# A change to a kernel

A Trainium2 kernel in Tile for eight cores. Each change is traced through the code before it is run; then its result is given, and at the end why.

## The inputs

From the reference program:

~~~python
kernel_name = 'mk_xattn_ffn_d1_seqx_r4_f7fc60'
~~~

The reference program's inputs, by name, type and shape, before any split over the cores:

~~~text
x: bfloat16 [4, 1024, 256]
ctx_768: bfloat16 [4, 154, 192]
L0_xattn_Wq: bfloat16 [256, 1024]
L0_xattn_Wk: bfloat16 [192, 1024]
L0_xattn_Wv: bfloat16 [192, 1024]
L0_xattn_Wo: bfloat16 [1024, 256]
L0_xattn_bo: bfloat16 [256]
L0_ffn_w_gate: bfloat16 [704, 256]
L0_ffn_w_up: bfloat16 [704, 256]
L0_ffn_w_down: bfloat16 [256, 704]
~~~

## The kernel

This version passes the check below. Lines that stand in the diff are not repeated here, as marked.

~~~python
from concourse import mybir
import concourse.bass as bass
from concourse.masks import make_identity
F32 = mybir.dt.float32
BF = mybir.dt.bfloat16
U16 = mybir.dt.uint16
I32 = mybir.dt.int32
U32 = mybir.dt.uint32
ALU = mybir.AluOpType
ACT = mybir.ActivationFunctionType
AX = mybir.AxisListType
GROUP = [list(range(8))]
def input_shard_spec():
    eight = ("core_a", "core_b", "hbm")
    return {
        "x": (("core_a", "core_b"), "hbm", None),
        "ctx_768": (("core_a", "core_b"), None, None),
        "L0_ffn_w_gate": (eight, None),
        "L0_ffn_w_up": (eight, None),
        "L0_ffn_w_down": (eight, None),
    }
def kernel(tc, ins, outs):
    nc = tc.nc
    out = outs[0]
    x, ctx = ins["x"], ins["ctx_768"]
    Wq, Wk, Wv = ins["L0_xattn_Wq"], ins["L0_xattn_Wk"], ins["L0_xattn_Wv"]
    Wo, bo = ins["L0_xattn_Wo"], ins["L0_xattn_bo"]
    wg, wu, wd = ins["L0_ffn_w_gate"], ins["L0_ffn_w_up"], ins["L0_ffn_w_down"]
    T, MR = 4, 26
    E = mybir.EngineType
    dve, act = nc.vector.tensor_copy, nc.scalar.copy
    EPS = 1e-5
    def bcast(ap, n):
# ... lines 34 to 41 stand in the diff
        ctx_a = cp.tile([128, 192], BF, name="ctx_a")
        ctx_b = cp.tile([MR, 192], BF, name="ctx_b")
        wk_sb = cp.tile([96, 2, 1024], BF, name="wk_sb")
        wq_sb = cp.tile([128, 2, 1024], BF, name="wq_sb")
# ... lines 46 to 116 stand in the diff
        def make_ctxT():
            tp = pf.tile([128, 2, 256], BF, name="ff")
            for k in range(2):
                nc.tensor.transpose(tp[0:96, k, 0:128], ctx_a[:, k * 96:(k + 1) * 96], ident[:])
                nc.tensor.transpose(tp[0:96, k, 128:154], ctx_b[:, k * 96:(k + 1) * 96], ident[0:MR, 0:MR])
            nc.scalar.copy(ctxT[:], tp[0:96, :, 0:154])
# ... lines 123 to 202 stand in the diff
            for i in range(2):
                c = q2 * 2 + i
                for k in range(2):
                    nc.tensor.matmul(pq[:, i, :], lhsT=wq_sb[:, k, c * 128:(c + 1) * 128], rhs=xnT[:, k, n0:n0 + 256],
                                     start=(k == 0), stop=(k == 1))
            eng(qTs[hh][:, q2 * 2:q2 * 2 + 2, :], pq[:])
        def dots(hh, g):
            qT, etM = qTs[hh], etMs[hh]
            c = 2 * g
            pdd = [pd.tile([128, 2, 256], F32, name="dd") for _ in range(2)]
            for u in range(2):
                for i in range(2):
                    nc.tensor.matmul(pdd[i][:, u, :], lhsT=kT[64 * i:64 * (i + 1), c + u, :],
                                     rhs=qT[64 * i:64 * (i + 1), c + u, :], start=True, stop=True)
            for i in range(2):
                nc.scalar.activation(etM[:, 2 * c + i:2 * c + i + 3:2, :], pdd[i][:], ACT.Exp, scale=0.125)
        def dots_rem(hh, g2):
            pr = pd.tile([128, 2, 256], F32, name="dd")
            for gi in range(2):
                for i in range(2):
                    c = g2 * 4 + gi * 2 + i
                    nc.tensor.matmul(pr[64 * i:64 * (i + 1), gi, :], lhsT=kR[:, c, :], rhs=qTs[hh][:, c, :], start=True, stop=True)
            nc.scalar.activation(etRs[hh][:, g2 * 2:g2 * 2 + 2, :], pr[:], ACT.Exp, scale=0.125)
        def av(hh, g):
            pas = []
            for t in range(2):
                ts = slice(t * 128, (t + 1) * 128)
                pa = pqa.tile([128, 260], F32, name="qa")
                nc.tensor.matmul(pa[:], lhsT=etRs[hh][:, g, ts], rhs=vR[:, g].rearrange("p j d -> p (j d)"),
                                 start=True, stop=False, skip_group_check=True)
                for j in range(4):
                    h = 4 * g + j
# ... lines 235 to 267 stand in the diff
            yield
            nc.vector.tensor_tensor(n[:], n[:], m[:], op=ALU.add)
            yield
            nc.vector.tensor_tensor(n[:], n[:], m[:], op=ALU.subtract)
            yield
            nc.vector.tensor_tensor(v(dst), v(n[:]), bj(sb[:]), op=ALU.mult)
            yield
        w_all = cp.tile([128, 8, 544], BF, name="w_all")
        w_q = cp.tile([128, 704], BF, name="w_q")
        wb = wt[:].rearrange("p (b j) -> p b j", j=16)
        w_s = cp.tile([128, 44], F32, name="w_s")
        w_r = cp.tile([128, 44], F32, name="w_r")
        w_n = cp.tile([128, 704], F32, name="w_n")
        w_m = cp.tile([128, 704], F32, name="w_m")
        def wquant1():
            w_amax = cp.tile([128, 44], F32, name="w_amax")
            nc.vector.tensor_reduce(out=w_amax[:], in_=wb, axis=AX.X, op=ALU.max, apply_absolute_value=True)
            yield
            nc.vector.tensor_scalar(w_s[:], w_amax[:], 1.0 / 6.0, 1e-12, op0=ALU.mult, op1=ALU.max)
            yield
            nc.vector.reciprocal(w_r[:], w_s[:])
            yield
            nc.vector.tensor_scalar(w_r[:], w_r[:], 1.0 - 2.0 ** -22, None, op0=ALU.mult)
            nc.gpsimd.tensor_tensor(w_n[:].rearrange("p (b j) -> p b j", j=16), wb, bcast(w_r[:], 16), op=ALU.mult)
            yield
        def wquant2():
            nc.vector.tensor_scalar(w_m[:].bitcast(U32), w_n[:].bitcast(U32), 0x7F800000, None, op0=ALU.bitwise_and)
            yield
            nc.vector.tensor_scalar(w_m[:], w_m[:], 1.0, 1.5 * 2.0 ** 22, op0=ALU.max, op1=ALU.mult)
            nc.gpsimd.tensor_tensor(w_n[:], w_n[:], w_m[:], op=ALU.add)
            nc.gpsimd.tensor_tensor(w_n[:], w_n[:], w_m[:], op=ALU.subtract)
            yield
        def wquant3():
            nc.vector.tensor_tensor(
                w_q[0:88, 0:512].rearrange("p (w j b) -> p w b j", w=2, j=16),
                w_n[0:88, 0:512].rearrange("p (w b j) -> p w b j", w=2, j=16),
                bcast(w_s[0:88, 0:32].rearrange("p (w b) -> p w b", w=2), 16), op=ALU.mult)
            nc.vector.tensor_tensor(
                w_q[96:128, :].rearrange("p (j b) -> p b j", j=16),
                w_n[96:128, :].rearrange("p (b j) -> p b j", j=16),
                bcast(w_s[96:128, :], 16), op=ALU.mult)
        def wshare():
            tp = pf.tile([128, 544], BF, name="ff")
            for i in range(4):
                nc.tensor.transpose(tp[:, i * 88:(i + 1) * 88], w_q[0:88, i * 128:(i + 1) * 128], ident[0:88, 0:88])
            for i in range(6):
                w = 128 if i < 5 else 64
                nc.tensor.transpose(tp[0:w, 352 + i * 32:352 + (i + 1) * 32], w_q[96:128, i * 128:i * 128 + w],
                                    ident[96:128, 96:128])
            nc.vector.tensor_copy(w_mine[:, 0:512], tp[:, 0:512])
            nc.vector.tensor_copy(w_mine[0:64, 512:544], tp[0:64, 512:544])
# ... lines 319 to 412 stand in the diff
                for g in list(gens):
                    if next(g, gens) is gens:
                        gens.remove(g)
        def step(g, n=1):
# ... lines 417 to 506 stand in the diff
~~~

## The check

Each version is built for the chip and then run in the instruction-level simulator with its race detector on. The run must end, and the outputs must be finite and agree with the reference within bounds. A version can fail by a data race, a semaphore race, a deadlock, NaN or inf, wrong values, a read of memory that it has not written, or a refusal by the build. The simulator fills memory that was never written with NaN and refuses most reads of bytes that still belong to an earlier tile. Tile gives a tile its slot at its first write; tiles of one tag take their slots in the order in which the code first writes them, while other ready work may be reordered; a deadlock over slots is found when the kernel is built. The race detector takes semaphore waits and drains, with what follows from them, as order. Queue order serves between TensorE's matmuls and transposes, except in the row-tile case below; on another engine it does not order a compute instruction's write after an earlier compute instruction's read, whatever the distance. It also counts as data races, when nothing orders them, two engines on one PSUM bank and 32-partition quadrant, reads included; two matmuls from different row tiles of one tiling mode into one bank and quadrant; and two Pool instructions in which different Q7 cores both read or both write the same 16 partitions, the cores being counted from each operand's start partition. A wait on an engine's compute instruction covers its earlier compute instructions. Most reads of SBUF or PSUM bytes last written under another tensor's name are refused, padding included.

## Change 1, to the kernel above

~~~diff
--- before.py
+++ after.py
@@ -34,8 +34,9 @@
         return ap.unsqueeze(len(ap.shape)).broadcast_to(list(ap.shape) + [n])
     with tc.sbuf_pool(name="const", bufs=1) as cp, tc.sbuf_pool(name="work", bufs=2) as wp, \
             tc.tile_pool(name="pd", bufs=3, space=bass.MemoryType.PSUM) as pd, \
-            tc.tile_pool(name="pq", bufs=3, space=bass.MemoryType.PSUM) as pqa, \
+            tc.tile_pool(name="pq", bufs=2, space=bass.MemoryType.PSUM) as pqa, \
             tc.tile_pool(name="pf", bufs=2, space=bass.MemoryType.PSUM) as pf, \
+            tc.tile_pool(name="pw", bufs=1, space=bass.MemoryType.PSUM) as pw_, \
             nc.allow_low_precision("bf16 working precision"):
         x_sb = cp.tile([128, T, 256], BF, name="x_sb")
         xv = x[0].rearrange("(t p) c -> p t c", p=128)
@@ -46,71 +47,73 @@
         wv_sb = cp.tile([96, 2, 1024], BF, name="wv_sb")
         wo_sb = cp.tile([128, 8, 256], BF, name="wo_sb")
         wt = cp.tile([128, 704], BF, name="wt")
-        bo_sb = cp.tile([128, 256], BF, name="bo_sb")
+        bo_sb = cp.tile([1, 256], BF, name="bo_sb")
+        junk = cp.tile([128, 512], BF, name="junk")
+        nc.vector.memset(junk[:], 0.0)
+        nc.vector.memset(wt[64:128, :], 0.0)
+        nc.vector.memset(wt[0:64, 512:704], 0.0)
         nc.sync.dma_start(out=x_sb[:, 0:2], in_=xv[:, 0:2])
         nc.scalar.dma_start(out=ctx_a[:], in_=ctx[0, 0:128, :])
-        nc.gpsimd.dma_start(out=ctx_b[:], in_=ctx[0, 128:154, :])
+        nc.scalar.dma_start(out=ctx_b[:], in_=ctx[0, 128:154, :])
         nc.scalar.dma_start(out=wk_sb[:], in_=Wk.rearrange("(k p) d -> p k d", p=96))
         nc.sync.dma_start(out=wq_sb[:], in_=Wq.rearrange("(k p) d -> p k d", p=128))
         nc.sync.dma_start(out=x_sb[:, 2:4], in_=xv[:, 2:4])
-        nc.vector.memset(wt[64:128, :], 0.0)
-        nc.vector.memset(wt[0:64, 512:704], 0.0)
-        nc.gpsimd.dma_start(out=wt[0:88, 0:256], in_=wg[:, :])
-        nc.gpsimd.dma_start(out=wt[0:88, 256:512], in_=wu[:, :])
-        nc.gpsimd.dma_start(out=wt[96:128, :], in_=wd[:, :])
+        nc.sync.dma_start(out=wt[0:88, 0:256], in_=wg[:, :])
+        nc.sync.dma_start(out=wt[0:88, 256:512], in_=wu[:, :])
+        nc.sync.dma_start(out=wt[96:128, :], in_=wd[:, :])
         nc.sync.dma_start(out=wv_sb[:], in_=Wv.rearrange("(k p) d -> p k d", p=96))
         nc.sync.dma_start(out=wo_sb[:], in_=Wo.rearrange("(k p) d -> p k d", p=128))
-        nc.gpsimd.dma_start(out=bo_sb[:], in_=bo[:].unsqueeze(0).broadcast_to([128, 256]))
+        nc.sync.dma_start(out=bo_sb[:], in_=bo[:].unsqueeze(0))
         ident = cp.tile([128, 128], BF, name="ident")
+        make_identity(nc, ident[:])
         mhalf = cp.tile([128, 1], F32, name="mhalf")
-        junk = cp.tile([128, 512], BF, name="junk")
         kR = cp.tile([128, 8, 64], BF, name="kR")
         ctxR = cp.tile([96, 2, 4, 32], BF, name="ctxR")
         vM = cp.tile([128, 16, 65], BF, name="vM")
         vR = cp.tile([128, 4, 4, 65], BF, name="vR")
         w_mine = cp.tile([128, 544], BF, name="w_mine")
-        nc.vector.memset(junk[:], 0.0)
+        ones = cp.tile([128, 128], BF, name="ones")
         nc.vector.memset(mhalf[:], -0.5)
-        make_identity(nc, ident[:])
+        nc.vector.memset(kR[:], 0.0)
         nc.vector.memset(ctxR[:], 0.0)
-        nc.vector.memset(kR[:], 0.0)
-        nc.vector.memset(vR[:], 0.0)
+        nc.gpsimd.memset(w_mine[64:128, 512:544], 0.0)
+        nc.gpsimd.memset(vR[:], 0.0)
         nc.gpsimd.memset(vM[:, :, 64:65], 1.0)
         for j in range(4):
             nc.gpsimd.memset(vR[32 * j:32 * j + MR, :, j, 64:65], 1.0)
-        nc.vector.memset(w_mine[:], 0.0)
-        pj = pd.tile([128, 512], F32, name="dd")
-        for _ in range(7):
-            nc.tensor.matmul(pj[:], lhsT=junk[:, 0:128], rhs=junk[:], start=True, stop=True)
-        def rstd_of(mv, n, name):
-            ve = wp.tile([128, n], F32, name=name + "_ve")
+        nc.gpsimd.memset(ones[:], 1.0)
+        pj = pw_.tile([128, 512], F32, name="pj")
+        def warm(n):
+            for _ in range(n):
+                nc.tensor.matmul(pj[:], lhsT=junk[:, 0:128], rhs=junk[:], start=True, stop=True)
+        def rstd_of(mv, rs, n):
+            ve = wp.tile([128, n], F32, name=f"ve{n}")
             nc.vector.tensor_scalar(ve[:], mv[:, :, 1], EPS, None, op0=ALU.add)
-            rs = wp.tile([128, n], F32, name=name + "_rs")
             nc.gpsimd.tensor_tensor(rs[:], ve[:], mhalf[:].broadcast_to([128, n]), op=ALU.pow)
-            return rs
         xnT = cp.tile([128, 2, 512], BF, name="xnT")
         ln1 = {}
         def ln1_stats(hh):
             mv = cp.tile([128, 2, 2], F32, name=f"mv1{hh}")
             st = cp.tile([128, 2, 6], F32, name=f"st1{hh}")
+            rs = cp.tile([128, 2], F32, name=f"rs1{hh}")
             for u in range(2):
                 nc.vector.bn_stats(st[:, u, :], x_sb[:, hh * 2 + u, :])
             for u in range(2):
                 nc.vector.bn_aggr(mv[:, u, :], st[:, u, :])
-            ln1[hh] = (mv, rstd_of(mv, 2, "ln1"))
+            rstd_of(mv, rs, 2)
+            ln1[hh] = [mv, rs]
         def ln1_apply(hh):
             mv, rs = ln1[hh]
-            xns = []
             for u in range(2):
-                t = hh * 2 + u
                 xn = wp.tile([128, 256], BF, name="xn")
-                nc.vector.tensor_scalar(xn[:], x_sb[:, t, :], mv[:, u, 0:1], rs[:, u:u + 1],
+                nc.vector.tensor_scalar(xn[:], x_sb[:, hh * 2 + u, :], mv[:, u, 0:1], rs[:, u:u + 1],
                                         op0=ALU.subtract, op1=ALU.mult)
-                xns.append(xn)
+                ln1[hh].append(xn)
+        def ln1_tr(hh):
             tp = pf.tile([128, 2, 2, 128], BF, name="ff")
             for u in range(2):
                 for k in range(2):
-                    nc.tensor.transpose(tp[:, k, u, :], xns[u][:, k * 128:(k + 1) * 128], ident[:])
+                    nc.tensor.transpose(tp[:, k, u, :], ln1[hh][2 + u][:, k * 128:(k + 1) * 128], ident[:])
             nc.vector.tensor_copy(xnT[:, :, hh * 256:(hh + 1) * 256], tp[:].rearrange("p k u n -> p k (u n)"))
         ctxT = cp.tile([96, 2, 154], BF, name="ctxT")
         kT = cp.tile([128, 8, 128], BF, name="kT")
@@ -123,80 +126,34 @@
         def make_ctxR():
             for k in range(2):
                 nc.vector.tensor_copy(ctxR[:, k, :, 0:MR], ctxT[:, k, 128:154].unsqueeze(1).broadcast_to([96, 4, MR]))
-        def make_k():
-            for c0 in range(0, 8, 2):
-                pk = pf.tile([128, 2, 256], F32, name="ff")
-                for c in (c0, c0 + 1):
-                    for k in range(2):
-                        nc.tensor.matmul(pk[:, c - c0, 0:154], lhsT=wk_sb[:, k, c * 128:(c + 1) * 128], rhs=ctxT[:, k, :],
-                                         start=(k == 0), stop=(k == 1))
-                nc.scalar.copy(kT[:, c0:c0 + 2, :], pk[:, :, 0:128])
-                nc.scalar.copy(kR[0:64, c0:c0 + 2, 0:MR], pk[0:64, :, 128:154])
-                nc.scalar.copy(kR[64:128, c0:c0 + 2, 32:32 + MR], pk[64:128, :, 128:154])
+        def make_k(g, pool, tag):
+            c0 = 2 * g
+            pk = pool.tile([128, 2, 256], F32, name=tag)
+            for c in (c0, c0 + 1):
+                for k in range(2):
+                    nc.tensor.matmul(pk[:, c - c0, 0:154], lhsT=wk_sb[:, k, c * 128:(c + 1) * 128], rhs=ctxT[:, k, :],
+                                     start=(k == 0), stop=(k == 1))
+            nc.scalar.copy(kT[:, c0:c0 + 2, :], pk[:, :, 0:128])
+            nc.vector.tensor_copy(kR[0:64, c0:c0 + 2, 0:MR], pk[0:64, :, 128:154])
+            nc.vector.tensor_copy(kR[64:128, c0:c0 + 2, 32:32 + MR], pk[64:128, :, 128:154])
         def make_v(hf):
             pv = pf.tile([128, 512], F32, name="ff")
             for k in range(2):
                 nc.tensor.matmul(pv[:], lhsT=ctxT[:, k, 0:128], rhs=wv_sb[:, k, hf * 512:(hf + 1) * 512],
                                  start=(k == 0), stop=(k == 1))
             nc.vector.tensor_copy(vM[:, hf * 8:(hf + 1) * 8, 0:64], pv[:].rearrange("p (h d) -> p h d", d=64))
-            pv = pf.tile([128, 512], F32, name="ff")
+            pv2 = pf.tile([128, 512], F32, name="ff")
             for k in range(2):
-                nc.tensor.matmul(pv[:], lhsT=ctxR[:, k].rearrange("p a b -> p (a b)"),
+                nc.tensor.matmul(pv2[:], lhsT=ctxR[:, k].rearrange("p j m -> p (j m)"),
                                  rhs=wv_sb[:, k, hf * 512:(hf + 1) * 512], start=(k == 0), stop=(k == 1))
-            pv4 = pv[:].rearrange("p (g j d) -> p g j d", g=2, j=4)
+            pv4 = pv2[:].rearrange("p (g j d) -> p g j d", g=2, j=4)
             for j in range(4):
                 nc.vector.tensor_copy(vR[32 * j:32 * (j + 1), hf * 2:hf * 2 + 2, j, 0:64], pv4[32 * j:32 * (j + 1), :, j, :])
         attn = cp.tile([128, T, 1024], BF, name="attn")
         qTs = [cp.tile([128, 8, 256], BF, name=f"qT{i}") for i in range(2)]
         etMs = [cp.tile([128, 16, 256], BF, name=f"etM{i}") for i in range(2)]
         etRs = [cp.tile([128, 4, 256], BF, name=f"etR{i}") for i in range(2)]
-        rall = [cp.tile([128, 2, 4, 4], F32, name=f"rall{i}") for i in range(2)]
-        ones = cp.tile([128, 1], BF, name="ones")
-        nc.gpsimd.memset(ones[:], 1.0)
-        def guard(hh):
-            rv = rall[hh][:].rearrange("p t g j -> p (t g j)")
-            ok = wp.tile([128, 32], F32, name="ok")
-            ok2 = wp.tile([128, 32], BF, name="ok2")
-            ok3 = wp.tile([128, 32], F32, name="ok3")
-            nc.gpsimd.tensor_scalar(ok[:], rv, 1e-30, None, op0=ALU.is_gt)
-            nc.gpsimd.tensor_scalar(ok3[:], rv, 1e30, None, op0=ALU.is_lt)
-            nc.gpsimd.tensor_tensor(ok2[:], ok[:], ok3[:], op=ALU.mult)
-            pc = pf.tile([1, 32], F32, name="ff")
-            nc.tensor.matmul(pc[:], lhsT=ones[:], rhs=ok2[:], start=True, stop=True)
-            cnt = cp.tile([1, 1], I32, name=f"cnt{hh}")
-            nc.vector.tensor_reduce(out=cnt[:], in_=pc[:], axis=AX.X, op=ALU.add)
-            return nc.values_load(cnt[:], engines=[E.PE, E.Activation, E.DVE], min_val=0, max_val=4096)
-        def fallback(hh):
-            for t in range(2):
-                ts = slice(t * 128, (t + 1) * 128)
-                for g in range(4):
-                    er = wp.tile([128, 4, 32], BF, name="er")
-                    nc.vector.memset(er[:], 0.0)
-                    for j in range(4):
-                        h = 4 * g + j
-                        i, c = h % 2, h // 2
-                        hp = slice(64 * i, 64 * (i + 1))
-                        pdd = pd.tile([128, 160], F32, name="dd")
-                        nc.tensor.matmul(pdd[:, 0:128], lhsT=qTs[hh][hp, c, ts], rhs=kT[hp, c, :], start=True, stop=True)
-                        nc.tensor.matmul(pdd[:, 128:160], lhsT=qTs[hh][hp, c, ts], rhs=kR[hp, c, 32 * i:32 * i + 32],
-                                         start=True, stop=True)
-                        mx = wp.tile([128, 1], F32, name="mx")
-                        nc.vector.tensor_reduce(out=mx[:], in_=pdd[:, 0:128 + MR], axis=AX.X, op=ALU.max)
-                        nc.vector.tensor_scalar(mx[:], mx[:], -0.125, None, op0=ALU.mult)
-                        em = wp.tile([128, 128], BF, name="em")
-                        nc.scalar.activation(em[:], pdd[:, 0:128], ACT.Exp, scale=0.125, bias=mx[:])
-                        nc.scalar.activation(er[:, j, 0:MR], pdd[:, 128:128 + MR], ACT.Exp, scale=0.125, bias=mx[:])
-                        tp = pf.tile([128, 128], BF, name="ff")
-                        nc.tensor.transpose(tp[:], em[:], ident[:])
-                        nc.vector.tensor_copy(etMs[hh][:, h, ts], tp[:])
-                    tp = pf.tile([128, 128], BF, name="ff")
-                    nc.tensor.transpose(tp[:], er[:].rearrange("p j m -> p (j m)"), ident[:])
-                    nc.vector.tensor_copy(etRs[hh][:, g, ts], tp[:])
-            for g in range(4):
-                av(hh, g)
-        def check_half(hh):
-            with tc.If(guard(hh) < 4096):
-                fallback(hh)
+        rall = cp.tile([128, T, 4, 4], F32, name="rall")
         def q_proj(hh, q2, eng):
             n0 = hh * 256
             pq = pqa.tile([128, 2, 256], F32, name="qa")
@@ -235,33 +192,71 @@
                     nc.tensor.matmul(pa[:, j * 65:(j + 1) * 65], lhsT=etMs[hh][:, h, ts], rhs=vM[:, h, :], start=False,
                                      stop=(j == 3), skip_group_check=True)
                 pas.append(pa[:].rearrange("p (j d) -> p j d", j=4))
-            rrs = []
             for t in range(2):
-                rr = rall[hh][:, t, g, :]
-                nc.vector.reciprocal(rr, pas[t][:, :, 64])
-                rrs.append(rr)
+                nc.vector.reciprocal(rall[:, 2 * hh + t, g, :], pas[t][:, :, 64])
             for t in range(2):
                 nc.vector.tensor_tensor(attn[:, hh * 2 + t, g * 256:(g + 1) * 256].rearrange("p (j d) -> p j d", j=4),
-                                        pas[t][:, :, 0:64], bcast(rrs[t], 64), op=ALU.mult)
-        def quant(dst, src, B, nm):
-            amax = wp.tile([128, B], F32, name=nm + "am")
-            nc.vector.tensor_reduce(out=amax[:], in_=src.rearrange("p (j b) -> p b j", j=16), axis=AX.X, op=ALU.max,
+                                        pas[t][:, :, 0:64], bcast(rall[:, 2 * hh + t, g, :], 64), op=ALU.mult)
+        def guard():
+            rv = rall[:].rearrange("p t g j -> p (t g j)")
+            ok = [wp.tile([128, 64], F32, name=f"ok{i}") for i in range(2)]
+            ok2 = wp.tile([128, 64], BF, name="ok2")
+            nc.gpsimd.tensor_scalar(ok[0][:], rv, 1e-30, None, op0=ALU.is_gt)
+            nc.gpsimd.tensor_scalar(ok[1][:], rv, 1e30, None, op0=ALU.is_lt)
+            nc.gpsimd.tensor_tensor(ok2[:], ok[0][:], ok[1][:], op=ALU.mult)
+            pc = pf.tile([1, 64], F32, name="ff")
+            nc.tensor.matmul(pc[:], lhsT=ones[:, 0:1], rhs=ok2[:], start=True, stop=True)
+            cnt = cp.tile([1, 1], I32, name="cnt")
+            nc.vector.tensor_reduce(out=cnt[:], in_=pc[:], axis=AX.X, op=ALU.add)
+            return cnt
+        def fallback(hh):
+            for t in range(2):
+                ts = slice(t * 128, (t + 1) * 128)
+                for g in range(4):
+                    er = wp.tile([128, 4, 32], BF, name="er")
+                    nc.vector.memset(er[:], 0.0)
+                    for j in range(4):
+                        h = 4 * g + j
+                        i, c = h % 2, h // 2
+                        hp = slice(64 * i, 64 * (i + 1))
+                        pdd = pd.tile([128, 160], F32, name="dd")
+                        nc.tensor.matmul(pdd[:, 0:128], lhsT=qTs[hh][hp, c, ts], rhs=kT[hp, c, :], start=True, stop=True)
+                        nc.tensor.matmul(pdd[:, 128:160], lhsT=qTs[hh][hp, c, ts], rhs=kR[hp, c, 32 * i:32 * i + 32],
+                                         start=True, stop=True)
+                        mx = wp.tile([128, 1], F32, name="mx")
+                        nc.vector.tensor_reduce(out=mx[:], in_=pdd[:, 0:128 + MR], axis=AX.X, op=ALU.max)
+                        nc.vector.tensor_scalar(mx[:], mx[:], -0.125, None, op0=ALU.mult)
+                        em = wp.tile([128, 128], BF, name="em")
+                        nc.scalar.activation(em[:], pdd[:, 0:128], ACT.Exp, scale=0.125, bias=mx[:])
+                        nc.scalar.activation(er[:, j, 0:MR], pdd[:, 128:128 + MR], ACT.Exp, scale=0.125, bias=mx[:])
+                        tp = pf.tile([128, 128], BF, name="ff")
+                        nc.tensor.transpose(tp[:], em[:], ident[:])
+                        nc.vector.tensor_copy(etMs[hh][:, h, ts], tp[:])
+                    tp = pf.tile([128, 128], BF, name="ff")
+                    nc.tensor.transpose(tp[:], er[:].rearrange("p j m -> p (j m)"), ident[:])
+                    nc.vector.tensor_copy(etRs[hh][:, g, ts], tp[:])
+            for g in range(4):
+                av(hh, g)
+        def quant(dst, src, nt, B, nm):
+            W = nt * 16 * B
+            amax = wp.tile([128, nt, B], F32, name=nm + "am")
+            nc.vector.tensor_reduce(out=amax[:], in_=src.rearrange("p t (j b) -> p t b j", j=16), axis=AX.X, op=ALU.max,
                                     apply_absolute_value=True)
             yield
-            s = wp.tile([128, B], F32, name=nm + "s")
+            s = wp.tile([128, nt, B], F32, name=nm + "s")
             nc.vector.tensor_scalar(s[:], amax[:], 1.0 / 6.0, 1e-12, op0=ALU.mult, op1=ALU.max)
             yield
-            sb = wp.tile([128, B], BF, name=nm + "sb")
+            sb = wp.tile([128, nt, B], BF, name=nm + "sb")
             nc.gpsimd.tensor_copy(sb[:], s[:])
-            r = wp.tile([128, B], BF, name=nm + "r")
+            r = wp.tile([128, nt, B], BF, name=nm + "r")
             nc.vector.reciprocal(r[:], s[:])
             yield
-            v = lambda ap: ap.rearrange("p (j b) -> p j b", j=16)
-            bj = lambda ap: ap.unsqueeze(1).broadcast_to([128, 16, B])
-            n = wp.tile([128, 16 * B], BF, name=nm + "n")
+            v = lambda ap: ap.rearrange("p t (j b) -> p t j b", j=16)
+            bj = lambda ap: ap.unsqueeze(2).broadcast_to([128, nt, 16, B])
+            n = wp.tile([128, nt, 16 * B], BF, name=nm + "n")
             nc.vector.tensor_tensor(v(n[:]), v(src), bj(r[:]), op=ALU.mult)
             yield
-            m = wp.tile([128, 16 * B], BF, name=nm + "m")
+            m = wp.tile([128, nt, 16 * B], BF, name=nm + "m")
             nc.vector.tensor_scalar(m[:].bitcast(U16), n[:].bitcast(U16), 0x7F80, None, op0=ALU.bitwise_and)
             yield
             nc.vector.tensor_scalar(m[:], m[:], 1.0, 96.0, op0=ALU.max, op1=ALU.mult)
@@ -319,94 +314,96 @@
             with tc.collective(replica_groups=GROUP, shared_outs=[w_all[:]], sems=1) as cc:
                 cc.remote_dma_broadcast_einops(w_all[:], w_mine[:], remote_sem=cc.sems[0], repeat="R p f -> S p R f")
                 cc.wait_inc(cc.sems[0], 16, acquire=[w_all[:]])
-        xb = cp.tile([128, T, 256], F32, name="xb")
         x1s = cp.tile([128, T, 256], F32, name="x1s")
         o_mine = cp.tile([128, T, 256], BF, name="o_mine")
+        xn2s = cp.tile([128, T, 256], BF, name="xn2s")
+        xqs = cp.tile([128, T, 256], BF, name="xqs")
         xqTs = cp.tile([128, T, 2, 128], BF, name="xqTs")
-        def proj(t):
+        gu = [[cp.tile([128, 704], BF, name=f"gu{t}{w}") for w in range(2)] for t in range(T)]
+        hs = [cp.tile([128, 704], BF, name=f"hh{t}") for t in range(T)]
+        hqs = [cp.tile([128, 704], BF, name=f"hq{t}") for t in range(T)]
+        pos, aTs = {}, {}
+        def proj_tr(t, eng):
             tpa = pf.tile([128, 8, 128], BF, name="ff")
             for c in range(8):
                 nc.tensor.transpose(tpa[:, c, :], attn[:, t, c * 128:(c + 1) * 128], ident[:])
-            aT = wp.tile([128, 8, 128], BF, name="aT")
-            nc.scalar.copy(aT[:], tpa[:])
-            yield
-            po = pf.tile([128, 256], F32, name="ff")
+            aTs[t] = aT = wp.tile([128, 8, 128], BF, name="aT")
+            eng(aT[:], tpa[:])
+        def proj_mm(t, pool=pf, tag="ff"):
+            pos[t] = po = pool.tile([128, 256], F32, name=tag)
+            nc.tensor.matmul(po[:], lhsT=ident[:], rhs=x_sb[:, t, :], start=True, stop=False)
+            nc.tensor.matmul(po[:], lhsT=ones[0:1, :], rhs=bo_sb[:], start=False, stop=False)
             for c in range(8):
-                nc.tensor.matmul(po[:], lhsT=aT[:, c, :], rhs=wo_sb[:, c, :], start=(c == 0), stop=(c == 7))
-            nc.vector.tensor_tensor(x1s[:, t, :], po[:], xb[:, t, :], op=ALU.add)
-            yield
-        xqs = {}
-        def xchain(t):
-            x1 = x1s[:, t, :]
-            mv2 = wp.tile([128, 1, 2], F32, name="mv2")
-            st = wp.tile([128, 6], F32, name="bnst")
-            nc.vector.bn_stats(st[:], x1)
-            yield
-            nc.vector.bn_aggr(mv2[:, 0, :], st[:])
-            yield
-            rs2 = rstd_of(mv2, 1, "ln2")
-            yield
-            xn2 = wp.tile([128, 256], BF, name="xn2")
-            nc.vector.tensor_scalar(xn2[:].rearrange("p (j b) -> p b j", j=16), x1.rearrange("p (b j) -> p b j", j=16),
-                                    mv2[:, 0, 0:1], rs2[:], op0=ALU.subtract, op1=ALU.mult)
-            yield
-            xqs[t] = xq = wp.tile([128, 256], BF, name="xq")
-            yield from quant(xq[:], xn2[:], 16, "x")
-        def xq_tr(t):
-            tpx = pf.tile([128, 2, 128], BF, name="ff")
-            for k in range(2):
-                nc.tensor.transpose(tpx[:, k, :], xqs[t][:, k * 128:(k + 1) * 128], ident[:])
-            nc.scalar.copy(xqTs[:, t], tpx[:])
-        gu = {}
-        def gateup(t, pool=pf, tag="ff"):
+                nc.tensor.matmul(po[:], lhsT=aTs[t][:, c, :], rhs=wo_sb[:, c, :], start=False, stop=(c == 7))
+        def xchain(p):
+            ts = (2 * p, 2 * p + 1)
+            mv = wp.tile([128, 2, 2], F32, name="mv2")
+            rs = wp.tile([128, 2], F32, name="rs2")
+            nb = wp.tile([128, 2], F32, name="nb2")
+            for u, t in enumerate(ts):
+                st = wp.tile([128, 6], F32, name="st2")
+                nc.vector.bn_stats(st[:], pos[t][:])
+                nc.scalar.copy(x1s[:, t, :], pos[t][:])
+                yield
+                nc.vector.bn_aggr(mv[:, u, :], st[:])
+                yield
+            rstd_of(mv, rs, 2)
+            for u, t in enumerate(ts):
+                nc.gpsimd.tensor_scalar(nb[:, u:u + 1], mv[:, u, 0:1], rs[:, u:u + 1], -1.0, op0=ALU.mult, op1=ALU.mult)
+            for u, t in enumerate(ts):
+                nc.scalar.activation(xn2s[:, t, :].rearrange("p (j b) -> p b j", j=16),
+                                     pos[t][:].rearrange("p (b j) -> p b j", j=16), ACT.Identity,
+                                     scale=rs[:, u:u + 1], bias=nb[:, u:u + 1])
+            yield
+            yield from quant(xqs[:, 2 * p:2 * p + 2, :], xn2s[:, 2 * p:2 * p + 2, :], 2, 16, "x")
+        def xq_tr(p):
+            tpx = pf.tile([128, 2, 2, 128], BF, name="ff")
+            for u in range(2):
+                for k in range(2):
+                    nc.tensor.transpose(tpx[:, u, k, :], xqs[:, 2 * p + u, k * 128:(k + 1) * 128], ident[:])
+            nc.scalar.copy(xqTs[:, 2 * p:2 * p + 2], tpx[:])
+        def gateup(t, pool, tag):
             xqT = xqTs[:, t]
             perm = lambda ap: ap.rearrange("p (j f b) -> p f b j", j=16, f=2)
-            gu[t] = []
-            for w in range(2):
-                d = wp.tile([128, 704], BF, name="sgyy"[2 * w:2 * w + 2])
-                gu[t].append(d)
-                for f in range(2):
+            for f in range(2):
+                for w in range(2):
                     pg = pool.tile([128, 352], F32, name=tag)
                     for k in range(2):
                         col = (w * 2 + k) * 88
                         nc.tensor.matmul(pg[:].rearrange("p (r i) -> p r i", r=4), lhsT=xqT[:, k, :],
                                          rhs=w_all[:, f * 4:(f + 1) * 4, col:col + 88], start=(k == 0), stop=(k == 1))
-                    nc.scalar.activation(perm(d[:])[:, f], pg[:].rearrange("p (b j) -> p b j", j=16),
+                    nc.scalar.activation(perm(gu[t][w][:])[:, f], pg[:].rearrange("p (b j) -> p b j", j=16),
                                          ACT.Silu if w == 0 else ACT.Identity)
-        hqs = {}
+        def hmul(t, eng):
+            eng.tensor_tensor(hs[t][:], gu[t][0][:], gu[t][1][:], op=ALU.mult)
         def hchain(t):
-            h = wp.tile([128, 704], BF, name="h")
-            nc.vector.tensor_tensor(h[:], gu[t][0][:], gu[t][1][:], op=ALU.mult)
-            yield
-            hqs[t] = hq = wp.tile([128, 704], BF, name="hq")
-            yield from quant(hq[:], h[:], 44, "h")
+            yield from quant(hqs[t][:].unsqueeze(1), hs[t][:].unsqueeze(1), 1, 44, "h")
         hTs = {}
         def hq_tr(t):
-            hq = hqs[t]
             tph = pf.tile([128, 6, 128], BF, name="ff")
             for c in range(6):
                 w = 128 if c < 5 else 64
-                nc.tensor.transpose(tph[0:w, c, :], hq[:, c * 128:c * 128 + w], ident[:])
-            hT = wp.tile([128, 6, 128], BF, name="hT")
+                nc.tensor.transpose(tph[0:w, c, :], hqs[t][:, c * 128:c * 128 + w], ident[:])
+            hTs[t] = hT = wp.tile([128, 6, 128], BF, name="hT")
             nc.scalar.copy(hT[:, 0:5, :], tph[:, 0:5, :])
             nc.scalar.copy(hT[0:64, 5, :], tph[0:64, 5, :])
-            hTs[t] = hT
         def down(t):
-            pw = pf.tile([128, 256], F32, name="ff")
+            pw = pqa.tile([128, 256], F32, name="qa")
             for c in range(6):
                 w = 128 if c < 5 else 64
                 nc.tensor.matmul(pw[:].rearrange("p (r i) -> p r i", r=8), lhsT=hTs[t][0:w, c, :],
                                  rhs=w_all[0:w, :, 352 + c * 32:352 + (c + 1) * 32], start=(c == 0), stop=(c == 5))
             nc.vector.tensor_tensor(o_mine[:, t, :], pw[:], x1s[:, t, :], op=ALU.add)
-        o_all = [cp.tile([128, 8, 2, 256], BF, name=f"o_all{t}") for t in range(2)]
-        ov = out[:, :, :].flatten().rearrange("(r u t p c) -> u p r t c", r=8, u=2, t=2, p=128)
-        def send(hh):
-            with tc.collective(replica_groups=GROUP, shared_outs=[o_all[hh][:]], sems=1) as cc:
-                cc.remote_dma_broadcast_einops(o_all[hh][:], o_mine[:, 2 * hh:2 * hh + 2, :], remote_sem=cc.sems[0],
+        ov = out[:, :, :].flatten().rearrange("(r t p c) -> t p r c", r=8, t=T, p=128)
+        o_pc = {}
+        def send(t0, n):
+            o_pc[t0] = oa = cp.tile([128, 8, n, 256], BF, name=f"o_all{t0}")
+            with tc.collective(replica_groups=GROUP, shared_outs=[oa[:]], sems=1) as cc:
+                cc.remote_dma_broadcast_einops(oa[:], o_mine[:, t0:t0 + n, :], remote_sem=cc.sems[0],
                                                repeat="R p t f -> S p R t f")
-                cc.wait_inc(cc.sems[0], 16, acquire=[o_all[hh][:]])
-            nc.sync.dma_start(out=ov[hh][:, :, 0], in_=o_all[hh][:, :, 0])
-            nc.scalar.dma_start(out=ov[hh][:, :, 1], in_=o_all[hh][:, :, 1])
+                cc.wait_inc(cc.sems[0], 16, acquire=[oa[:]])
+            for i in range(n):
+                (nc.sync, nc.scalar)[i].dma_start(out=ov[t0 + i], in_=oa[:, :, i])
         def go(*gens):
             gens = list(gens)
             while gens:
@@ -417,90 +414,104 @@
             for _ in range(n):
                 next(g, None)
         with tc.manual_schedule(engines={E.PE, E.Activation, E.DVE}):
+            warm(8)
             ln1_stats(0)
             make_ctxT()
+            warm(2)
             ln1_stats(1)
-            make_k()
+            make_k(0, pqa, "qa")
             ln1_apply(0)
+            make_k(1, pqa, "qa")
+            ln1_tr(0)
+            make_k(2, pqa, "qa")
+            make_k(3, pqa, "qa")
             make_ctxR()
             q_proj(0, 0, dve)
-            q_proj(0, 1, act)
-            dots_rem(0, 0)
+            q_proj(0, 1, dve)
             dots(0, 0)
             q_proj(0, 2, dve)
+            dots(0, 1)
+            dots_rem(0, 0)
             q_proj(0, 3, dve)
-            w1 = wquant1()
-            go(w1)
-            dots(0, 1)
             ln1_apply(1)
+            dots(0, 2)
+            ln1_tr(1)
             make_v(0)
+            dots(0, 3)
+            go(wquant1())
             make_v(1)
-            nc.gpsimd.tensor_tensor(xb[:], x_sb[:], bo_sb[:].unsqueeze(1).broadcast_to([128, T, 256]), op=ALU.add)
+            dots_rem(0, 1)
             av(0, 0)
-            dots_rem(0, 1)
-            dots(0, 2)
             go(wquant2())
-            q_proj(1, 0, dve)
+            q_proj(1, 0, act)
+            q_proj(1, 1, act)
             av(0, 1)
-            dots(0, 3)
-            q_proj(1, 1, dve)
+            dots(1, 0)
             av(0, 2)
-            wquant3()
-            q_proj(1, 2, dve)
+            q_proj(1, 2, act)
+            dots(1, 1)
+            dots_rem(1, 0)
             av(0, 3)
             q_proj(1, 3, act)
+            wquant3()
+            proj_tr(0, dve)
+            dots(1, 2)
+            proj_tr(1, dve)
+            dots(1, 3)
+            proj_mm(0)
+            dots_rem(1, 1)
+            proj_mm(1)
             wshare()
-            check_half(0)
-            p0, p1 = proj(0), proj(1)
-            dots_rem(1, 0)
-            step(p0)
-            step(p1)
-            dots(1, 0)
-            step(p0)
-            step(p1)
-            x0, x1 = xchain(0), xchain(1)
-            for _ in range(3):
-                step(x0); step(x1)
-            dots(1, 1)
             av(1, 0)
-            for _ in range(3):
-                step(x0); step(x1)
-            dots_rem(1, 1)
-            dots(1, 2)
+            x01 = xchain(0)
+            step(x01, 3)
             av(1, 1)
-            for _ in range(3):
-                step(x0); step(x1)
-            dots(1, 3)
+            step(x01, 2)
             av(1, 2)
-            go(x0, x1)
+            step(x01, 2)
+            av(1, 3)
+            go(x01)
+            cnt = guard()
             xq_tr(0)
+            proj_tr(2, act)
+            gateup(0, pd, "dd")
+            proj_tr(3, act)
+            hmul(0, nc.gpsimd)
+            proj_mm(2)
+            gateup(1, pd, "dd")
+            proj_mm(3)
+            hmul(1, nc.gpsimd)
+            x23 = xchain(1)
+            h0, h1, h2, h3 = [hchain(t) for t in range(T)]
+            go(x23, h0)
+            with tc.If(nc.values_load(cnt[:], engines=[E.PE, E.Activation, E.DVE, E.Pool], min_val=0, max_val=8192) < 8192):
+                for hh in range(2):
+                    fallback(hh)
+                for p in range(2):
+                    for t in (2 * p, 2 * p + 1):
+                        proj_tr(t, act)
+                        proj_mm(t)
+                    go(xchain(p))
+                xq_tr(0)
+                for t in range(2):
+                    gateup(t, pd, "dd")
+                    hmul(t, nc.vector)
+                go(hchain(0))
             xq_tr(1)
-            av(1, 3)
-            gateup(0)
-            check_half(1)
-            p2, p3 = proj(2), proj(3)
-            step(p2)
-            gateup(1)
-            step(p3)
-            h0, h1 = hchain(0), hchain(1)
-            step(h0, 3)
-            step(p2)
-            step(p3)
-            x2, x3 = xchain(2), xchain(3)
-            go(h0, x2)
             hq_tr(0)
-            xq_tr(2)
-            go(h1, x3)
+            gateup(2, pd, "dd")
+            hmul(2, nc.gpsimd)
             down(0)
+            gateup(3, pd, "dd")
+            hmul(3, nc.gpsimd)
+            go(h1)
             hq_tr(1)
-            xq_tr(3)
-            gateup(2, pd, "dd")
-            gateup(3, pd, "dd")
             down(1)
-            send(0)
-            go(hchain(2), hchain(3))
+            send(0, 2)
+            go(h2, h3)
             hq_tr(2)
             hq_tr(3)
             down(2)
+            send(2, 1)
             down(3)
-            send(1)
+            send(3, 1)
~~~

### Trace

1. Hunks in order.
   - Pools: pq goes from 3 to 2 buffers, and a new PSUM pool `pw` has 1.
   - Loads: `bo_sb` becomes [1,256]; gpsimd DMAs move to sync or scalar; memsets of `wt` move ahead of its DMAs.
   - Constants: `ones` becomes [128,128], and the `w_mine` memset shrinks to [64:128, 512:544]; `warm` writes `pj`.
   - LN1: split into stats, apply and `ln1_tr`.
   - K/V: `make_k` takes a pool and tag; the `kR` copies go to DVE.
   - Guard: one [128,4,4,4] `rall`, one `cnt`, one `tc.If`.
   - `quant` gains an `nt` dimension.
   - Projection: `proj_tr` and `proj_mm` (pool default `pf`, tag `"ff"`), residual and bias on PE, and `pos[t]` left in PSUM.
   - `xchain` works on pairs and reads `pos`.
   - Tail: `gateup`, `hmul`, `hchain`, `down`, and `send` by piece.
   - The manual schedule is rewritten.

2. PSUM space. pd 3 + pq 2 + pf 2 + pw 1 = 8 buffers, one bank each. The largest tiles are `[128, 8, 128]` BF = 2048 bytes and `[128, 2, 256]` F32 = 2048 bytes. The Trainium skill gives 8 banks of 2 KiB per partition, so this fits exactly.

3. `w_mine`, now only partly cleared. `wshare` copies `w_mine[:, 0:512]` and `w_mine[0:64, 512:544]`; the memset covers [64:128, 512:544]. Together they cover all 544 columns. Within `tp`, columns 0:352 and 352:512 receive 128 rows each (i = 0 to 4), and 512:544 receives 64 rows, which are all that is read. Every byte has a writer.

4. `bo_sb` as a matmul operand. `lhsT=ones[0:1, :], rhs=bo_sb[:]` has K = 1, M = 128, N = 256, and both operands start at partition 0. `ones` is fully set by `nc.gpsimd.memset(ones[:], 1.0)`. The group in `po` starts with `start=True` on the identity matmul, and the others accumulate into the same bank. The operands are legal.

5. `wt` memsets against the loads. `memset(wt[64:128, :], 0.0)` overlaps the DMA to `wt[0:88, 0:256]` at rows 64:88. It is written earlier in the code, and Tile orders the write after write. Rows 88:96 stay zero for `wquant1`. This closes.

6. `make_k` in pq, 2 slots. Groups 0 to 3 take slots 0, 1, 0, 1. Group 2 waits for the ACT and DVE copies of group 0. On DVE these stand before `ln1_apply(0)`; on PE group 2 comes after `ln1_tr(0)`. The `ln1_tr(0)` transposes need `xn`, which DVE writes after the group 0 copies, and those need only group 0. No cycle appears.

7. Slots of `"ff"` (2) around the first projection. Does any tile stay alive while later code asks for a third? The schedule reads:
   `proj_tr(0, dve)`, `dots(1, 2)`, `proj_tr(1, dve)`, `dots(1, 3)`, `proj_mm(0)`, `dots_rem(1, 1)`, `proj_mm(1)`, `wshare()`, `av(1, 0)`, `x01 = xchain(0)`, `step(x01, 3)`.
   The tiles of the tag, in first-write order, are:
   - tpa(0): one slot, released by `eng(aT[:], tpa[:])` on DVE.
   - tpa(1): the other slot, released likewise.
   - po(0), from `pos[t] = po = pool.tile([128, 256], F32, name=tag)` with `pool=pf, tag="ff"`: the slot of tpa(0).
   - po(1): the slot of tpa(1). Both calls pass only `t`, so the defaults hold.
   - `wshare`'s `tp = pf.tile([128, 544], BF, name="ff")`: a third live tile.

8. Can po(0) or po(1) be released before `wshare` writes `tp`? Their readers are in `xchain(0)`: `nc.vector.bn_stats(st[:], pos[t][:])`, `nc.scalar.copy(x1s[:, t, :], pos[t][:])`, and the `ACT.Identity` activation reading `pos[t][:]`. The body is a generator: it issues nothing until `step(x01, 3)`, which follows `wshare()`. No other line reads `pos`. At `wshare`'s first transpose both slots therefore belong to tiles with readers not yet issued.

9. Could those readers run ahead on other queues? The block is `tc.manual_schedule(engines={E.PE, E.Activation, E.DVE})`, which names these three engines for code order. DVE order is: `nc.vector.tensor_copy(w_mine[:, 0:512], tp[:, 0:512])`, the second `w_mine` copy, the reciprocals and multiplies of `av(1, 0)`, then `bn_stats` on po(0). The cycle:
   - PE: the first transpose of `wshare` waits for a slot, that is for the release of po(0) or po(1).
   - Release of po(0) needs its `bn_stats` on DVE and the later activation.
   - DVE: `bn_stats` stands behind the `w_mine` copy.
   - The `w_mine` copy waits for the `wshare` transposes on PE.

   Releasing po(1) instead needs the second trip's `bn_stats`, still further along DVE. PE's own queue also closes a cycle: `av(1, 0)`'s matmuls are behind the blocked transposes, and DVE's reads of their `pa` tiles come before `bn_stats`. The activation needs `rs` and `nb`, computed from both `bn_aggr` results. Pool is not in the fixed set, but no Pool instruction releases `po`.

10. The old schedule for comparison of order: `wshare()` came before the `proj` generators were stepped, and each `po` was consumed on DVE right after its matmuls, so nothing was held across `wshare`. Here the residence of `po` extends across it.

11. Second pair. Before `proj_mm(2)` and `proj_mm(3)` the tag serves `guard`'s `pc`, `xq_tr(0)`, `proj_tr(2)` and `proj_tr(3)`. `gateup` uses `pd`. After `proj_mm(3)` comes `go(x23, h0)` with no `"ff"` request. That pair holds two slots and no third is asked for. In the `If`, `proj_tr(1)` runs with po(0) holding one slot; the other serves tpa, then po(1) after the ACT copy. Both close, so the trouble is confined to `wshare`.

12. Other places, briefly. `pj` is written only by PE and never read. `send(2, 1)` and `send(3, 1)` use distinct `o_all` names, each with its own `cc.sems[0]` and `wait_inc` of 16. `down` uses `pqa`, free after the `av` calls. `rstd_of`'s Pool power reads `ve` across all 128 partitions from start 0, with no mixing of cores. No earlier fault is visible.

13. Weighing. The slot cycle of steps 7 to 9 depends on no timing: two `po` tiles fill both `"ff"` buffers, and `wshare` needs a third before any of their readers can be reached. Slot deadlocks are found when the kernel is built, so it would be met before any run. The forecast is a deadlock at the build.

Verdict before the run: it deadlocks (chance of passing: 4 in 100).

### Result

The version deadlocked.

~~~text
concourse.bass_interp.DeadlockException: Deadlock detected!
Tile ff_569 (needed by I-570, InstMatmult from kernel.py::307) is waiting for a slot of tag 'ff' (without tag= or offset=, a tile's tag is its name) of pool 'pf' (bufs=2); all of that tag's slots are held by ff_541, ff_558.
If the tiles on a line above must be live at the same time, raise bufs= for their tag or give some of them another tag.
Core 0, ins I-571, InstMatmult from kernel.py::307 deadlocked waiting for instruction I-570, InstMatmult from kernel.py::307 to start in instruction I-571
Core 0, ins I-572, InstMatmult from kernel.py::307 deadlocked waiting for instruction I-570, InstMatmult from kernel.py::307 to start in instruction I-572
Core 0, ins I-574, InstMatmult from kernel.py::310 deadlocked waiting for instruction I-573, InstMatmult from kernel.py::307 to start in instruction I-574
Core 0, ins I-574, InstMatmult from kernel.py::310 deadlocked waiting for instruction I-571, InstMatmult from kernel.py::307 to start in instruction I-574
Core 0, ins I-574, InstMatmult from kernel.py::310 deadlocked waiting for instruction I-572, InstMatmult from kernels/tile_own_a
~~~

## Trying a fix

Steps 7 to 9 found it: `ff_569`, first written by I-570 in `wshare`, asks for a third `ff` slot while `ff_541` and `ff_558`, the two `po` tiles, hold both. The repair must place `wshare()` before `proj_mm(0)`, where both `tpa` readers are already issued.

~~~diff
--- before.py
+++ after.py
@@ -459,8 +459,8 @@
             proj_tr(1, dve)
             dots(1, 3)
+            wshare()
             proj_mm(0)
             dots_rem(1, 1)
             proj_mm(1)
-            wshare()
             av(1, 0)
             x01 = xchain(0)
~~~

Now `tp` takes the slot of tpa(0), po(0) that of tpa(1), and po(1) that of `tp` after the `w_mine` copies. The next `ff` tile is `pc`, after `go(x01)`, when every reader of both has been issued. No tile or PSUM byte is added. A hidden fault may show: the Pool memset of all of `vR` and those from partition 32j split cores differently, safe only if Tile waits between them. A pass is likelier. Chance of passing: 70 in 100.

The patched version passed the check.

The run confirms that with `wshare()` ahead of `proj_mm(0)` the slots close and no second fault shows in the check; nothing ran on a chip. The patch cures the fault, but the projections now stand behind `wshare()` on PE. "The repair must place `wshare()`" is too strong: another pool through `proj_mm`'s arguments would likely do, untested. The forecast's differing split holds for j = 1 to 3; at j = 0 both memsets start at partition 0.

## Why change 1 failed

The deciding rule is the message's: two live tiles hold both buffers of a tag while a third asks, and, by the code order that `tc.manual_schedule` fixes, the DVE readers needed to free them stand behind copies that wait for the asker's transposes. Before the change `wshare()` ran before any `proj` generator was stepped, so no `po` was live across it. The build stops while the instructions are being ordered, so no program exists and nothing reaches a chip.

The trace in hindsight. The forecast of the trace was right. Steps 7 to 9 decided it. Step 1 is false in "memsets of `wt` move ahead of its DMAs": they already stood ahead of those DMAs and now stand ahead of all the loads. Step 3 is right about the rows, but its "(i = 0 to 4)" fits only 352:512; 0:352 comes from `range(4)`. Step 9's "PE's own queue also closes a cycle" is sound. The failing build left steps 11 and 12 unreached; the patched version keeps their lines and passed.

To carry over. When a change leaves a result in PSUM for later readers, follow its tile in the fixed engine order to the step that issues its last reader, which need not be a generator's first step. If no `tc.If` or loop lies in between, at each first write of a tile of its tag up to there, count the tiles whose last access is not yet issued, the new one included, and compare with `bufs`.
